# A change to a kernel

A Trainium2 kernel in raw Bass. Each change is traced through the code before it is run; then its result is given, and at the end why.

## The inputs

The reference program's inputs, by name, type and shape:

~~~text
L0_attn_x: float32 [8, 512, 128]
L0_attn_W_qkv: float32 [128, 384]
L0_ffn_gate_weight: float32 [32, 128]
L0_ffn_e_score_correction_bias: float32 [32]
L0_ffn_experts_gate_up: float32 [32, 128, 128]
L0_ffn_experts_down: float32 [32, 128, 64]
L0_ffn_shared_gate_w: float32 [128, 128]
L0_ffn_shared_up_w: float32 [128, 128]
L0_ffn_shared_down_w: float32 [128, 128]
L1_attn_q_w: float32 [128, 128]
L1_attn_q_b: float32 [128]
L1_attn_k_w: float32 [128, 128]
L1_attn_k_b: float32 [128]
L1_attn_v_w: float32 [128, 128]
L1_attn_v_b: float32 [128]
L1_attn_o_w: float32 [128, 128]
L1_attn_o_b: float32 [128]
L1_attn_qn_scale: float32 [128]
L1_attn_kn_scale: float32 [128]
L1_ffn_w_gate: int32 [384, 128]
L1_ffn_w_up: int32 [384, 128]
L1_ffn_w_down: int32 [128, 384]
~~~

## The kernel

This version passes the check below. Parts that the changes do not touch are left out, as marked.

~~~python
from contextlib import ExitStack
import concourse.bass as bass
from concourse import mybir
F32 = mybir.dt.float32
F32R = mybir.dt.float32r
BF16 = mybir.dt.bfloat16
U32 = mybir.dt.uint32
I32 = mybir.dt.int32
ALU = mybir.AluOpType
ACT = mybir.ActivationFunctionType
AX = mybir.AxisListType
P = 128
NB = 8
T = 512
NT = T // P
H = 16
HD = P // H
HG = 4
NG = H // HG
CT = P // HG
PARTS = 3
QKR = PARTS * PARTS * HD
QKP = 96
MXR = QKP + PARTS
UN = 2
NU = NG * NT * (HG // UN)
PSLOTS = 4
NE = NG * NT
E = 32
EI = 64
# ... lines 31 to 40 left out
S1_N = H * NT
FB = 3
V_AT, Q_AT, K_AT = 17, 20, 23
MT_AT = (40, 5)
OT_AT = (26, 42, 58, 10)
SUM_AT, STATS_AT, NORM_AT = 11, 12, 15
LOOP_U = 8
LOOP_U1 = 16
V1_AT, RMS_AT, SCALE_AT = 2, 16, 18
# ... lines 50 to 55 stand in the diff
BANK = {t: i % FB for i, t in enumerate(TURNS)}
def exists(turn, b):
    if not isinstance(b, int):
        return True
    first, last = {"q": (0, NB - 2), "k": (0, NB - 2), "v": (0, NB - 1), "max0": (0, NB - 1),
                   "o3": (2, NB)}.get(turn, (0, NB - 1) if isinstance(turn, int) else (1, NB))
    return first <= b <= last
def turn_before(turn, b):
    order = TURNS[:TURNS.index(turn)]
# ... lines 65 to 75 left out
def layernorm_buffers(ctx, nc, name):
    def sb(n, shape):
        return ctx.enter_context(nc.sbuf_tensor(f"{name}_{n}", shape, F32))
    def sem(n):
        return ctx.enter_context(nc.semaphore(f"{name}_{n}"))
    return {"st": sb("st", [P, NT, 6]), "mv": sb("mv", [P, NT, 2]), "ve": sb("ve", [P, NT]),
            "rstd": sb("rstd", [P, NT]), "gate": sb("gate", [P, 1]),
            "dve": sem("ln_dve"), "pool": sem("ln_pool"), "x_done": sem("x_done")}
# ... lines 84 to 105 left out
def split_in_parts(eng, ops, src, rest, parts, k, split, parts_done, zero=None):
    def copy(dst, a):
        if zero is None:
            return ops.tensor_copy(dst, a)
        return ops.tensor_tensor(dst, a, zero, ALU.add)
    copy(parts[:, 0, :], src).then_inc(split, 1)
    eng.wait_ge(split, 3 * k + 1)
    ops.tensor_tensor(rest, src, parts[:, 0, :], ALU.subtract).then_inc(split, 1)
    eng.wait_ge(split, 3 * k + 2)
    copy(parts[:, 1, :], rest).then_inc(split, 1)
    eng.wait_ge(split, 3 * k + 3)
    ops.tensor_tensor(parts[:, 2, :], rest, parts[:, 1, :], ALU.subtract).then_inc(parts_done, 1)
# ... lines 118 to 129 left out
def attention0(nc, g, x_t, w_qkv, load_more, more_in):
    X, ident = g["X"], g["ident"]
    scratch = [[nc.dram_tensor(f"parts_{n}{i}", [5, P, T], BF16).ap() for i in range(2)] for n in "qk"]
    with ExitStack() as ctx:
        def sb(name, shape, dt=F32):
            return ctx.enter_context(nc.sbuf_tensor("a0_" + name, shape, dt))
        def sem(name):
            return ctx.enter_context(nc.semaphore("a0_" + name))
        w = sb("w", [P, 3, P])
        xt = [sb(f"xt{i}", [P, T]) for i in range(2)]
        qk = sb("qk", [P, 2, T])
        rest = sb("rest", [P, 2, T])
        parts = sb("parts", [P, 2, PARTS, T], BF16)
        qs = [sb(f"qs{i}", [P, H, T], BF16) for i in range(2)]
        ks = [sb(f"ks{i}", [P, H, T], BF16) for i in range(2)]
        va = [sb(f"va{i}", [P, NT, H, CT]) for i in range(2)]
        prob = sb("prob", [P, PSLOTS, UN, T])
        osb = sb("osb", [P, 2, T])
        nmax = sb("nmax", [P, H, NT])
        mrest = sb("mrest", [HH * NT, P])
        mparts = sb("mparts", [HH * NT, PARTS, P], BF16)
        rec = sb("rec", [P, NT, HG])
        att = sb("att", [P, NT, P])
        ln = layernorm_buffers(ctx, nc, "a0")
        ps_s = ctx.enter_context(nc.psum_tensor("a0_ps_s", [P, 2, UN, T], F32))
        ps_f = ctx.enter_context(nc.psum_tensor("a0_ps_f", [P, FB, T], F32))
        ps_o = ctx.enter_context(nc.psum_tensor("a0_ps_o", [P, T], F32))
        w_in, x_in, xt_in = sem("w_in"), g["x_in"], [sem(f"xt_in{i}") for i in range(2)]
        cleared = sem("cleared")
        q_done, k_done, v_done = sem("q_done"), sem("k_done"), sem("v_done")
        q_taken, k_taken, v_taken = sem("q_taken"), sem("k_taken"), sem("v_taken")
        split, parts_done = sem("split"), sem("parts_done")
        parts_out, fill_in, max_in = sem("parts_out"), sem("fill_in"), sem("max_in")
        stack_in = [sem(f"stack_in{i}") for i in range(NG)]
        s1_done, max_done = sem("s1_done"), sem("max_done")
        mt_done, mt_chain, mt_split, mt_parts = (sem(f"mt_{n}") for n in ("done", "chain", "split", "parts"))
        s2_done, exp_done, pv_done = sem("s2_done"), sem("exp_done"), sem("pv_done")
        o_taken, ot_done, rec_done, att_done, sum_done = (
            sem(n) for n in ("o_taken", "ot_done", "rec_done", "att_done", "sum_done"))
        S2_C, EXP_C, PV_C, O_C, OT_C, ATT_C = NU, 2, PSLOTS // 2, 1, 2, 1
        PARTS_C, OUT_C, MAX_C = 2, 3 * 16, PARTS * 16
        block = ctx.enter_context(nc.Block())
        @block.sync
        def _(sp):
            def load_xt(b, p):
                sp.dma_start(xt[p][:, :], x_t[:, bass.ds(b * T, T)]).then_inc(xt_in[p], 16)
            def parts_to_dram(b, p):
                for n, seg in ((0, 0), (1, 0), (1, 1)):
                    if seg == 0:
                        sp.wait_ge(parts_done, 2 * b + n + 1 + PARTS_C)
                    dst = scratch[n][p].rearrange("r p t -> p r t")
                    if seg == 0:
                        sp.dma_start(dst[:, 0:PARTS, :], parts[:, n, :, :]).then_inc(parts_out, 16)
                    else:
                        sp.dma_start(dst[:, PARTS:5, :], parts[:, n, 0:2, :]).then_inc(parts_out, 16)
            def stack(b, p, grp, before=False):
                if before:
                    sp.wait_ge(s2_done, NU * (b - 2) + (grp + 1) * (NU // NG) + S2_C)
                for n, dst in ((0, qs), (1, ks)):
                    src = scratch[n][p]
                    src = bass.AP(tensor=src.tensor, offset=grp * HG * T,
                                  ap=[[n * HD * H * T, PARTS], [H * T, PARTS * HD], [1, HG * T]])
                    sp.dma_start(dst[p][0:QKR, grp * HG:(grp + 1) * HG, :], src).then_inc(stack_in[grp], 16)
            def max_rows(b, p, half_no):
                sp.wait_ge(mt_parts, 2 * b + half_no + 1)
                for r in range(PARTS):
                    sp.dma_start(qs[p][QKP + r:QKP + r + 1, half_no * HH:(half_no + 1) * HH, :],
                                 mparts[:, r, :]).then_inc(max_in, 16)
            def step(b, p, qk_on, front, back):
                if back:
                    max_rows(b, p, 1)
                if front and back:
                    stack(b + 1, 1 - p, NG - 1, True)
                if qk_on:
                    sp.wait_ge(v_done, b + 1)
                    load_xt(b + 2, p)
                    parts_to_dram(b + 2, p)
                if front:
                    max_rows(b + 1, 1 - p, 0)
                if qk_on:
                    sp.wait_ge(parts_out, 48 * (b + 3) + OUT_C)
                    for grp in range(NG - 1):
                        stack(b + 2, p, grp, True)
            load_xt(0, 0)
            sp.dma_start(w[:, :, :], w_qkv.rearrange("d (a c) -> d a c", a=3)).then_inc(w_in, 16)
            load_xt(1, 1)
            for i in range(2):
                for dst, value, r0, r1 in ((qs, 0, QKR, QKP), (ks, 0, QKR, QKP), (ks, 1, QKP, MXR)):
                    src = bass.AP(tensor=g["fill"].tensor, offset=value * H * T, ap=[[0, r1 - r0], [1, H * T]])
                    sp.dma_start(dst[i][r0:r1, :, :], src).then_inc(fill_in, 16)
            parts_to_dram(0, 0)
            sp.wait_ge(parts_out, 48 + OUT_C)
            for grp in range(NG):
                stack(0, 0, grp)
            sp.dma_start(X[:, :, :, :], g["x"].rearrange("b (k p) d -> p b k d", p=P)).then_inc(x_in, 16)
            parts_to_dram(1, 1)
            max_rows(0, 0, 0)
            sp.wait_ge(parts_out, 96 + OUT_C)
            for grp in range(NG - 1):
                stack(1, 1, grp)
            load_more(sp)
            with sp.Fori(0, (NB - 2) // 2) as i:
                step(2 * i, 0, True, True, True)
# ... lines 233 to 239 stand in the diff
                act.wait_ge(ready, value)
                nc.scalar.activation(dst, src, ACT.Copy).then_inc(done, 1)
            def take_v(b, p):
                take(va[p][:, :, :, 0:HD],
                     ps_f[:, BANK["v"], :].rearrange("p (k h d) -> p k h d", k=NT, h=H), v_done, b + 1, v_taken)
            def take_qk(b, n):
                act.wait_ge(parts_done, 2 * b + n - 1 + PARTS_C)
                take(qk[:, n, :], ps_f[:, BANK["qk"[n]], :], (q_done, k_done)[n], b + 1, (q_taken, k_taken)[n])
# ... lines 248 to 270 left out
            act.wait_ge(cleared, 4)
# ... lines 272 to 276 left out
        def _(pe):
# ... lines 278 to 280 left out
            pe.wait_ge(w_in, 16)
# ... lines 282 to 291 left out
            def qk_product(b, p, n):
                pe.wait_ge(xt_in[p], 8 * (b - p) + 16)
                nc.tensor.matmul(ps_f[:, BANK["qk"[n]], :], w[:, n, :], xt[p][:, :], start=True,
                                 stop=True).then_inc((q_done, k_done)[n], 1)
            def s1(b, p, n):
                h, qt = n // NT, n % NT
                if n % (S1_N // NG) == 0:
                    pe.wait_ge(stack_in[h // HG], 32 * (b + 1))
                nc.tensor.matmul(ps_f[:, BANK[n], :], qs[p][0:QKP, h, qt * P:(qt + 1) * P], ks[p][0:QKP, h, :],
                                 start=True, stop=True).then_inc(s1_done, 1)
            def free_bank(b, t):
# ... lines 303 to 306 left out
                if isinstance(t, int):
                    pe.wait_ge(max_done, S1_N * b + t + 1)
                elif t in "qk":
# ... lines 310 to 316 left out
            def take_turn(b, p, t, qk_on, front, back, tail):
                if isinstance(t, int):
# ... lines 319 to 325 left out
                elif t in "qk":
                    if qk_on:
                        free_bank(b, t)
                        qk_product(b + 1, 1 - p, "qk".index(t))
# ... lines 330 to 344 left out
            def s2(b, p, u):
# ... lines 346 to 349 left out
                for i in range(UN):
                    h = grp * HG + pair * UN + i
                    mm = nc.tensor.matmul(ps_s[:, u % 2, i, :], ks[p][0:MXR, h, kt * P:(kt + 1) * P],
                                          qs[p][0:MXR, h, :], start=True, stop=True)
                mm.then_inc(s2_done, 1)
            def pv(b, p, e):
# ... lines 356 to 361 left out
                for j in range(HG):
                    mm = nc.tensor.matmul(ps_o[j * CT:(j + 1) * CT, :], va[p][:, kt, grp * HG + j, :],
# ... lines 364 to 391 left out
            pe.wait_ge(fill_in, 6 * 16)
# ... lines 393 to 397 left out
        def _(dve):
            dve.sem_inc(max_in, MAX_C)
            dve.sem_inc(att_done, ATT_C)
            for i in range(2):
                nc.vector.memset(va[i][:, :, :, HD + 1:CT], 0.0).then_inc(cleared, 1)
                nc.vector.memset(va[i][:, :, :, HD:HD + 1], 1.0).then_inc(cleared, 1)
# ... lines 404 to 407 left out
            def split_max(b, half_no):
                k = 2 * b + half_no
                src = ps_f[0:HH * NT, BANK[f"max{half_no}"], 0:P]
                dve.wait_ge(max_in, MAX_C * k + MAX_C)
                dve.wait_ge(mt_done, k + 1)
                nc.vector.tensor_copy(mparts[:, 0, :], src).then_inc(mt_chain, 1)
                dve.wait_ge(mt_chain, 2 * k + 1)
                nc.vector.tensor_tensor(mrest[:, :], src, mparts[:, 0, :], ALU.subtract).then_inc(mt_split, 1)
# ... lines 416 to 420 left out
            def divide(b, grp):
                o = ps_f[:, BANK[f"o{grp}"], :].rearrange("p (k j c) -> p k j c", k=NT, c=CT)
                dve.wait_ge(ot_done, NG * b + grp + 1 + OT_C)
                dve.wait_ge(att_done, NG * b + grp + ATT_C)
                nc.vector.reciprocal(rec[:, :, :], o[:, :, :, HD]).then_inc(rec_done, 1)
                dve.wait_ge(rec_done, NG * b + grp + 1)
                dst = att[:, :, grp * HG * HD:(grp + 1) * HG * HD].rearrange("p k (j c) -> p k j c", c=HD)
                nc.vector.tensor_tensor(dst, o[:, :, :, 0:HD],
                                        rec[:, :, :].unsqueeze(3).broadcast_to([P, NT, HG, HD]),
# ... lines 430 to 436 left out
            def units(b, p, u0, u1, qk_on, front, back, tail):
                if isinstance(b, int) and b == 0:
                    dve.wait_ge(x_in, 16)
                for u in range(u0, u1):
                    for second in range(2):
                        for t in turns_of(u, second):
# ... lines 443 to 456 left out
                            if front and isinstance(t, int):
                                reduce_max(b + 1, t)
            for n in range(2):
                dve.wait_ge((q_taken, k_taken)[n], 1)
                split_in_parts(dve, nc.vector, qk[:, n, :], rest[:, n, :], parts[:, n, :, :], n, split, parts_done)
# ... lines 462 to 467 left out
        def _(pool):
            pool.sem_inc(parts_done, PARTS_C)
            pool.sem_inc(parts_out, OUT_C)
            def split_qk(b, n):
                pool.wait_ge(parts_out, OUT_C * b + OUT_C)
                pool.wait_ge((q_taken, k_taken)[n], b + 1)
                split_in_parts(pool, nc.gpsimd, qk[:, n, :], rest[:, n, :], parts[:, n, :, :], 2 * b + n, split,
                               parts_done, g["zero"][:, :].broadcast_to([P, T]))
            def units(b, p, u0, u1, qk_on, front, back, tail):
                if u0 == 0 and tail:
                    layernorm_pool(nc, pool, g, ln, b - 1)
                if u1 == NU and qk_on:
                    split_qk(b + 2, 0)
# ... lines 481 to 487 stand in the diff
        def sb(name, shape, dt=F32):
# ... lines 489 to 501 stand in the diff
        ms = sb("ms", [P, NT])
        rr = sb("rr", [P, NT])
        xrt = sb("xrt", [P, T])
        turned = sb("turned", [P, 2, T])
        att_t = sb("att_t", [P, T])
        xt = [sb(f"xt{i}", [P, T]) for i in range(2)]
        qk = sb("qk", [P, 2, T])
        rest = sb("rest", [P, T])
        parts = sb("parts", [P, 2, PARTS, T], BF16)
        qs = [sb(f"qs{i}", [P, H, T], BF16) for i in range(2)]
        ks = [sb(f"ks{i}", [P, H, T], BF16) for i in range(2)]
        va = [sb(f"va{i}", [P, NT, H, CT]) for i in range(2)]
        prob = sb("prob", [P, PSLOTS, UN, T])
        osb = sb("osb", [P, 2, T])
        rec = sb("rec", [P, NT, HG])
        att = sb("att", [P, NT, P])
        ln = layernorm_buffers(ctx, nc, "a1")
        ps_s = ctx.enter_context(nc.psum_tensor("a1_ps_s", [P, 2, UN, T], F32))
# ... lines 520 to 548 stand in the diff
                        sp.wait_ge(parts_done, 2 * b + n + 1 + PARTS_C)
                    dst = scratch[n][p].rearrange("r p t -> p r t")
                    if seg == 0:
                        sp.dma_start(dst[:, 0:PARTS, :], parts[:, n, :, :]).then_inc(parts_out, 16)
                    else:
# ... lines 554 to 565 stand in the diff
                    stack(b + 1, 1 - p)
                if qk_on:
                    parts_to_dram(b + 2, p)
# ... lines 569 to 579 stand in the diff
                step(2 * i + 1, 1, True, True)
            step(NB - 2, 0, False, True)
        @block.scalar
        def _(act):
            def take(dst, src, ready, value, done):
                act.wait_ge(ready, value)
                nc.scalar.activation(dst, src, ACT.Copy).then_inc(done, 1)
            def take_o(b, grp):
                act.wait_ge(ot_done, NG * b + grp - 1 + OT_C)
                take(osb[:, grp % 2, :], ps_o[:, :], pv_done, NE * b + NT * (grp + 1) + PV_C, o_taken)
            def units(b, p, u0, u1, qk_on, front, back, tail):
                for u in range(u0, u1):
                    if back:
# ... lines 593 to 595 left out
                        nc.scalar.activation(prob[:, u % PSLOTS, :, :], ps_s[:, u % 2, :, :], ACT.Sigmoid,
                                             scale=float(HD) ** -0.5).then_inc(exp_done, 1)
# ... lines 598 to 604 left out
        def _(pe):
# ... lines 606 to 608 left out
            pe.wait_ge(w_scaled, 2)
# ... lines 610 to 615 left out
            def front_use(b, p, k, v_too):
# ... lines 617 to 621 left out
                        pe.wait_ge(v_taken, b)
                if k >= 2:
                    pe.wait_ge(f_taken, FN * b + max(k - 1, 2))
                if k < 2:
                    src = (xb, xr)[k]
                    for kt in range(NT):
                        mm = nc.tensor.transpose(ps_f[:, k, kt * P:(kt + 1) * P], src[:, kt, :], g["ident"][:, :])
                else:
                    mm = nc.tensor.matmul(ps_f[:, k % 2, :], w[:, k - 2, :], xrt[:, :], start=True, stop=True)
# ... lines 631 to 638 stand in the diff
                    mm = nc.tensor.matmul(ps_s[:, u % 2, i, :], ks[p][0:QKP, h, kt * P:(kt + 1) * P],
                                          qs[p][0:QKP, h, :], start=True, stop=True)
                mm.then_inc(s2_done, 1)
            def pv(b, p, e):
                grp, kt = e // NT, e % NT
                if e == 0:
                    pe.wait_ge(v_taken, b + 1)
                if kt == 0:
                    pe.wait_ge(o_taken, NG * b + grp + O_C)
                pe.wait_ge(exp_done, NU * b + 2 * e + 2 + EXP_C)
                for j in range(HG):
                    mm = nc.tensor.matmul(ps_o[j * CT:(j + 1) * CT, :], va[p][:, kt, grp * HG + j, :],
# ... lines 651 to 681 left out
            def units(b, p, u0, u1, qk_on, front, back, tail):
                for u in range(u0, u1):
# ... lines 684 to 687 left out
                    if u % 2 == 1 and (back if u > 1 else tail):
                        pv(*((b, p, u // 2 - 1) if u > 1 else (b - 1, 1 - p, NE - 1)))
                    if u % 8 == TURN_AT and (back if u > 8 else tail):
                        turn_o(*((b, u // 8 - 1) if u > 8 else (b - 1, NG - 1)))
                    if u == ALL_AT and tail:
                        turn_all(b - 1)
                    if u == PROJECT_AT and tail:
                        project(b - 1)
                    if u == X_AT and tail:
# ... lines 697 to 702 stand in the diff
            turn_all(NB - 1)
            project(NB - 1)
            pe.wait_ge(y_taken, NB + Y_C)
            turn_x_next(NB - 1, NG * NB + ATT_C)
        @block.vector
        def _(dve):
            dve.sem_inc(y_taken, Y_C)
# ... lines 710 to 719 stand in the diff
            def rms(b):
                c = 4 * b
                nc.vector.tensor_copy(xb[:, :, :], X[:, b, :, :]).then_inc(x_step, 1)
                dve.wait_ge(x_step, c + 1)
                nc.vector.tensor_tensor(xr[:, :, :], xb[:, :, :], xb[:, :, :], ALU.mult).then_inc(x_step, 1)
                dve.wait_ge(x_step, c + 2)
                nc.vector.tensor_reduce(ms[:, :], xr[:, :, :], AX.X, ALU.add).then_inc(x_step, 1)
                dve.wait_ge(x_step, c + 3)
                nc.vector.tensor_scalar(ms[:, :], ms[:, :], 1.0 / P, RMS_EPS, ALU.mult, ALU.add).then_inc(x_step, 1)
# ... lines 729 to 732 left out
            def take_front(b, p, k):
# ... lines 734 to 738 left out
                if k % 2 == 0:
                    dve.wait_ge(parts_done, 2 * b + n - 1 + PARTS_C)
                    dve.wait_ge(rope_done, 2 * b + n + R_C)
                nc.vector.scalar_tensor_tensor(turned[:, k % 2, :], ps_f[:, k % 2, :], bqk[:, k - 2:k - 1],
                                               (cos, sin)[k % 2][:, :], ALU.add, ALU.mult).then_inc(f_taken, 1)
                if k % 2:
                    dve.wait_ge(f_taken, FN * b + k + 1)
                    nc.vector.tensor_tensor(qk[:, n, :], turned[:, 0, :], turned[:, 1, :],
                                            ALU.add).then_inc(rope_done, 1)
            def take_v(b, p):
                if not isinstance(b, int) or b >= 2:
                    dve.wait_ge(pv_done, NE * (b - 1) + PV_C)
                dve.wait_ge(v_done, b + 1)
                nc.vector.tensor_tensor(va[p][:, :, :, 0:HD],
                                        ps_f[:, 1, :].rearrange("p (k h d) -> p k h d", k=NT, h=H),
                                        vb[:, :].rearrange("p (h d) -> p h d", h=H).unsqueeze(1).broadcast_to(
                                            [P, NT, H, HD]), ALU.add).then_inc(v_taken, 1)
            def divide(b, grp):
                o = ps_t[:, :, :].rearrange("p k (j c) -> p k j c", c=CT)
                dve.wait_ge(ot_done, NG * b + grp + 1 + OT_C)
                nc.vector.tensor_scalar_add(rec[:, :, :], o[:, :, :, HD], RENORM_EPS).then_inc(rec_done, 1)
# ... lines 760 to 762 left out
                dst = att[:, :, grp * HG * HD:(grp + 1) * HG * HD].rearrange("p k (j c) -> p k j c", c=HD)
                nc.vector.tensor_tensor(dst, o[:, :, :, 0:HD],
                                        rec[:, :, :].unsqueeze(3).broadcast_to([P, NT, HG, HD]),
                                        ALU.mult).then_inc(att_done, 1)
            def take_all(b):
                dve.wait_ge(at_done, b + 1)
                nc.vector.tensor_copy(att_t[:, :], ps_t[:, :, :]).then_inc(at_taken, 1)
            def add_x(b):
                dve.wait_ge(y_done, b + 1)
                nc.vector.tensor_tensor(att[:, :, :], ps_t[:, :, :],
                                        ob[:, :].unsqueeze(1).broadcast_to([P, NT, P]), ALU.add).then_inc(y_taken, 1)
                dve.wait_ge(y_taken, b + 1 + Y_C)
# ... lines 775 to 780 stand in the diff
                nc.vector.memset(ln["gate"][:, :], 0.0)
                nc.vector.tensor_copy(xn[:, :, :], X[:, b, :, :]).then_inc(xn_done, 1)
            def part_x(b):
                src = ps_t[:, :, :].rearrange("p k d -> p (k d)")
                dve.wait_ge(x_turned, b + 1)
                nc.vector.memset(ln["gate"][:, :], 0.0)
                nc.vector.tensor_copy(xh[:, b, :], src).then_inc(x_hi, 1)
                dve.wait_ge(x_hi, b + 1)
                nc.vector.tensor_tensor(xl[:, b, :], src, xh[:, b, :], ALU.subtract).then_inc(x_parted, 1)
            def units(b, p, u0, u1, qk_on, front, back, tail):
                if isinstance(b, int) and b == 0 and u0 == 0:
                    prepare_ffn_weights(nc, dve, ff)
                for u in range(u0, u1):
# ... lines 794 to 800 left out
                        add_x(b - 1)
                    if u == NORM1_AT and tail:
                        norm(b - 1)
                    if u == X_AT and tail:
                        part_x(b - 1)
                    if u == RMS_AT and qk_on:
                        rms(b + 2)
                    if u == SCALE_AT and qk_on:
# ... lines 809 to 814 stand in the diff
            add_x(NB - 1)
            norm(NB - 1)
            part_x(NB - 1)
        @block.gpsimd
        def _(pool):
            pool.sem_inc(parts_done, PARTS_C)
            pool.sem_inc(parts_out, OUT_C)
            def split_qk(b, n):
                pool.wait_ge(parts_out, OUT_C * b + OUT_C)
                pool.wait_ge(rope_done, 2 * b + n + 1 + R_C)
                split_in_parts(pool, nc.gpsimd, qk[:, n, :], rest[:, :], parts[:, n, :, :], 2 * b + n, split,
                               parts_done, g["zero"][:, :].broadcast_to([P, T]))
            def units(b, p, u0, u1, qk_on, front, back, tail):
                if u0 == 0 and tail:
                    layernorm_pool(nc, pool, g, ln, b - 1)
# ... lines 830 to 837 stand in the diff
    def sb(name, shape):
        return ctx.enter_context(nc.sbuf_tensor("g_" + name, shape, F32))
    def sem(name):
        return ctx.enter_context(nc.semaphore(name))
    return {"X": sb("X", [P, NB, NT, P]), "ident": sb("ident", [P, P]), "eps": sb("eps", [P, NT]),
            "neg_half": sb("neg_half", [P, NT]), "zero": sb("zero", [P, 1]), "x": x, "fill": fill, "ident_in": ident_in,
            "x_in": sem("x_in"), "x_out": sem("x_out"), "consts_in": sem("consts_in"), "consts": sem("consts")}
def setup(nc, g):
# ... lines 846 to 855 left out
def turn_x_and_route(nc, g, r, ctx, xh, xl, weights, gate):
    X, exp_logits = g["X"], g["exp_logits"]
    xt = ctx.enter_context(nc.sbuf_tensor("moe_xt", [P, NB, T], F32))
    ps = ctx.enter_context(nc.psum_tensor("moe_ps_x", [P, 2, T], F32))
    ps_l0 = ctx.enter_context(nc.psum_tensor("moe_ps_l0", [P, T], F32))
    ps_l = ctx.enter_context(nc.psum_tensor("moe_ps_l", [P, 2 * T // E, E], F32))
    turned, copied, x_hi, w_hi, parted, logits, exp_done = (
        ctx.enter_context(nc.semaphore("moe_" + n))
        for n in ("turned", "copied", "x_hi", "w_hi", "parted", "logits", "exp_done"))
    W_POOL, X_POOL = (1, 2), range(5)
    with nc.Block() as block:
# ... lines 867 to 882 left out
        def _(act):
            def weight_hi(n):
                nc.scalar.activation(weights[n][1][:, :, :], weights[n][0][:, :, :], ACT.Copy).then_inc(w_hi, 1)
            def x_part(b):
                act.wait_ge(copied, b + 1)
                nc.scalar.activation(xh[:, b, :], xt[:, b, :], ACT.Copy).then_inc(x_hi, 1)
# ... lines 889 to 901 left out
        def _(dve):
# ... lines 903 to 913 left out
            for b in range(NB):
                if b not in X_POOL:
                    dve.wait_ge(x_hi, b + 1)
                    nc.vector.tensor_tensor(xl[:, b, :], xt[:, b, :], xh[:, b, :], ALU.subtract).then_inc(parted, 1)
        @block.gpsimd
        def _(pool):
# ... lines 920 to 923 left out
            for b in X_POOL:
                pool.wait_ge(x_hi, b + 1)
                nc.gpsimd.tensor_tensor(xl[:, b, :], xt[:, b, :], xh[:, b, :], ALU.subtract).then_inc(parted, 1)
def router_buffers(ctx, nc, g):
    def sb(name, shape, dt=F32):
        return ctx.enter_context(nc.sbuf_tensor("r_" + name, shape, dt))
    r = {n: sb(n, shape) for n, shape in (
# ... lines 931 to 934 left out
    r["cpart"] = sb("cpart", [P, NT, PARTS, E], BF16)
    r["identb"] = sb("identb", [P, P], BF16)
    r["vec"] = ctx.enter_context(nc.semaphore("r_vec"))
# ... lines 938 to 940 left out
def route_step(nc, dve, g, r, b, k):
# ... lines 942 to 960 left out
    if not (isinstance(b, int) and b == 0 and k == 0):
        dve.wait_ge(vec, STEPS * b + k)
    if k == 0:
        v.memset(r["carrier"][:, :], 0.0)
        ins = v.tensor_scalar(e1[:, :, :], g["exp_logits"][:, bass.ds(b * NT, NT), :], 1.0, None, ALU.add)
# ... lines 966 to 1013 left out
def feed_forward(nc, g, name, n_un, xh, xl, wg, wu, wd, routed=None, out=None):
    with ExitStack() as ctx:
        def sb(n, shape, dt=F32):
            return ctx.enter_context(nc.sbuf_tensor(f"{name}_{n}", shape, dt))
        def sem(n):
            return ctx.enter_context(nc.semaphore(f"{name}_{n}"))
# ... lines 1020 to 1034 left out
        ps = ctx.enter_context(nc.psum_tensor(f"{name}_ps", [P, 8, T], F32))
        ps_g, ps_u, ps_d, ps_t = ps[:, 0:RG, :], ps[:, RG:2 * RG, :], ps[:, 6, :], ps[:, 7, :]
        if routed:
            r, sel = routed
            ct = sb("ct", [PARTS * E, T], BF16)
            ps_c = ps[:, 4:6, :]
            ps_ct = ps[0:PARTS * E, 7, :].bitcast(BF16)
        g_done, u_done, c_done, silu_done, prod_done, hid_done, hh_done, hl_done, d_done, d_taken = (
            sem(n) for n in ("g_done", "u_done", "c_done", "silu_done", "prod_done", "hid_done", "hh_done",
                             "hl_done", "d_done", "d_taken"))
        t_done, t_taken, ct_turned, ct_taken = (sem(n) for n in ("t_done", "t_taken", "ct_turned", "ct_taken"))
# ... lines 1046 to 1056 left out
        def at(b, j, delay=0):
            back, j = -((j - delay) // n_un), (j - delay) % n_un
            if isinstance(b, int) and not 0 <= b - back < NB:
# ... lines 1060 to 1074 left out
        def routes(b):
            return routed and not (isinstance(b, int) and b + 1 >= NB)
        block = ctx.enter_context(nc.Block())
        if out is not None:
            @block.sync
            def _(sp):
                rows = out.rearrange("b (k p) d -> p b k d", p=P)
                with sp.Fori(0, NB) as b:
                    sp.wait_ge(ln["x_done"], b + 2)
                    sp.dma_start(rows[:, bass.ds(b, 1), :, :], X[:, bass.ds(b, 1), :, :]).then_inc(g["x_out"], 16)
                sp.wait_ge(g["x_out"], 16 * NB)
        @block.tensor
        def _(pe):
# ... lines 1088 to 1093 left out
            def unit(b, j):
                n = n_un * b + j
                x_parts = (xh[:, b, :], xl[:, b, :])
# ... lines 1097 to 1117 left out
            def turn(b):
                pe.wait_ge(d_taken, b + 1 + C)
                pe.wait_ge(t_taken, b + C)
                if routed:
                    pe.wait_ge(ct_taken, min(b + 2, NB) if isinstance(b, int) else b + 2)
# ... lines 1123 to 1125 left out
            def turn_ct(b):
                pe.wait_ge(r["vec"], STEPS * (b + 1))
                if not isinstance(b, int) or b >= 2:
# ... lines 1129 to 1169 left out
        def _(dve):
# ... lines 1171 to 1174 left out
            def unit(b, j):
# ... lines 1176 to 1178 left out
                dst, src = hid[:, hid_at(j), :], (gated[:, j % 2, :], ps_u[:, bank(j), :])
                if j < n_c:
                    nc.vector.tensor_tensor(prod[:, j % 2, :], *src, ALU.mult).then_inc(prod_done, 1)
# ... lines 1182 to 1186 left out
                else:
                    dve.wait_ge(hl_done, n - since(j, hid_at) + 1 + C)
                    nc.vector.tensor_tensor(dst, *src, ALU.mult).then_inc(prod_done, 1)
                    dve.wait_ge(prod_done, n + 1 + C)
                    nc.vector.memset(ln["gate"][:, :], 0.0).then_inc(hid_done, 1)
            def copy_ct(b):
                if not isinstance(b, int) or b > 0:
# ... lines 1194 to 1231 left out
def prepare_ffn_weights(nc, dve, ff):
    done, w, n = ff["done"], ff["w"], 0
    dve.wait_ge(ff["in"], 16 * len(ff["weights"]))
    for _, ints, hi, lo in ff["weights"]:
        nc.vector.tensor_copy(w[:, :, :], ints[:, :, :]).then_inc(done, 1)
        dve.wait_ge(done, n + 1)
        nc.vector.tensor_scalar(w[:, :, :], w[:, :, :], WEIGHT_SCALE, None, ALU.mult).then_inc(done, 1)
        dve.wait_ge(done, n + 2)
        nc.vector.tensor_copy(hi[:, :, :], w[:, :, :]).then_inc(done, 1)
        dve.wait_ge(done, n + 3)
        nc.vector.tensor_tensor(lo[:, :, :], w[:, :, :], hi[:, :, :], ALU.subtract).then_inc(done, 1)
        n += 4
        dve.wait_ge(done, n)
def program(nc, ident, fill, iota, sel, x, x_t, w_qkv, gate_t, bias, wg, wu, wd, w1, b1, v_b, o_b, qn, kn, cos, sin,
# ... lines 1246 to 1251 stand in the diff
                return ctx.enter_context(nc.sbuf_tensor(name, shape, dt))
            raw = [sb(f"moe_w{n}", [P, FF, P]) for n in "gud"]
            sel_sb = sb("moe_sel", [PARTS * E, NPAIR, P], BF16)
            gate_sb = sb("router_gate", [P, E])
            g["bias"], g["iota"] = sb("moe_bias", [P, E]), sb("moe_iota", [P, E])
            moe_in = part.enter_context(nc.semaphore("moe_in"))
            def load_moe(sp):
                for dst, src in zip(raw + [sel_sb], (wg, wu, wd, sel)):
                    sp.dma_start(dst[:, :, :], src).then_inc(moe_in, 16)
                sp.dma_start(gate_sb[:, :], gate_t).then_inc(moe_in, 16)
# ... lines 1262 to 1268 stand in the diff
            g["exp_logits"] = sb("moe_exp", [P, NB * NT, E])
            r = router_buffers(part, nc, g)
            with ExitStack() as turning:
                turn_x_and_route(nc, g, r, turning, xh, xl, weights, gate_sb)
            feed_forward(nc, g, "moe", FF, xh, xl, *(w[1:] for w in weights),
                         routed=(r, sel_sb))
        with ExitStack() as part:
            def sb(name, shape, dt=F32):
                return part.enter_context(nc.sbuf_tensor(name, shape, dt))
            shape = [P, NH3, P]
            ff = {"in": part.enter_context(nc.semaphore("ff_in")), "done": part.enter_context(nc.semaphore("ff_done")),
                  "w": sb("ff_w", shape),
# ... lines 1281 to 1287 stand in the diff
    r = {}
    r["ident"] = np.eye(P, dtype=np.float32)
    r["fill"] = np.stack([np.zeros(H * T), np.ones(H * T)]).astype("bfloat16")
    r["iota"] = np.arange(E, dtype=np.float32)
    sel = np.zeros((PARTS, E, NPAIR, P), np.float32)
    for j in range(NPAIR):
        sel[:, 2 * j, j, :EI] = 1
        sel[:, 2 * j + 1, j, EI:] = 1
    r["sel"] = sel.reshape(PARTS * E, NPAIR, P).astype("bfloat16")
    x = np.asarray(i["L0_attn_x"])
    r["x"] = x
    r["x_t"] = np.ascontiguousarray(x.reshape(NB * T, P).T)
    dims, heads = np.divmod(np.arange(P), H)
    order = heads * HD + dims
    turned = heads * HD + (dims ^ 1)
    w = np.asarray(i["L0_attn_W_qkv"])
    r["w_qkv"] = np.ascontiguousarray(np.concatenate([w[:, :P][:, order], w[:, P:2 * P][:, order], w[:, 2 * P:]], 1))
# ... lines 1305 to 1307 left out
    for n, (a, shared_w) in {"wg": (gu[:, :EI], i["L0_ffn_shared_gate_w"]),
                             "wu": (gu[:, EI:], i["L0_ffn_shared_up_w"])}.items():
        rows = np.concatenate([a.reshape(E * EI, P), np.asarray(shared_w)], 0)
        r[n] = np.ascontiguousarray(rows.T.reshape(P, FF, P))
# ... lines 1312 to 1315 left out
    r["w1"] = np.ascontiguousarray(np.stack([q[:, order], q[:, turned], k[:, order], k[:, turned], v, o], 1))
    qb, kb = np.asarray(i["L1_attn_q_b"]), np.asarray(i["L1_attn_k_b"])
    r["b1"] = np.ascontiguousarray(np.stack([qb[order], qb[turned], kb[order], kb[turned]], 1))
    r["v_b"], r["o_b"] = np.asarray(i["L1_attn_v_b"]), np.asarray(i["L1_attn_o_b"])
    r["qn"] = np.asarray(i["L1_attn_qn_scale"]).reshape(P, 1)
    r["kn"] = np.asarray(i["L1_attn_kn_scale"]).reshape(P, 1)
    inv = (1.0 / np.float32(10000.0) ** (np.arange(0, HD, 2, dtype=np.float32) / np.float32(HD))).astype(np.float32)
    freq = inv[dims % (HD // 2)][:, None] * np.arange(T, dtype=np.float32)[None, :]
    r["cos"] = np.cos(freq).astype(np.float32)
    r["sin"] = (np.sin(freq) * np.where(dims % 2, 1, -1)[:, None]).astype(np.float32)
# ... lines 1326 to 1329 left out
def kernel(**inputs):
# ... lines 1331 to 1335 left out
    for name, a in layouts(inputs).items():
        arrays[f"in_{name}"] = a
        args.append(nc.dram_tensor(f"in_{name}", a.shape, _mybir.dt.from_np(a.dtype), kind="ExternalInput").ap())
# ... lines 1339 to 1342 left out
~~~

## The check

Each version is built for the chip and then run in the instruction-level simulator with its race detector on. The run must end, and the outputs must be finite and agree with the reference within bounds. A version can fail by a data race, a semaphore race, a deadlock, NaN or inf, wrong values, a read of memory that it has not written, or a refusal by the build. The simulator fills memory that was never written with NaN and refuses most reads of bytes that still belong to an earlier tile. The race detector takes semaphore waits and drains, with what follows from them, as order. Queue order serves between TensorE's matmuls and transposes, except in the row-tile case below; on another engine it does not order a compute instruction's write after an earlier compute instruction's read, whatever the distance. It also counts as data races, when nothing orders them, two engines on one PSUM bank and 32-partition quadrant, reads included; two matmuls from different row tiles of one tiling mode into one bank and quadrant; and two Pool instructions in which different Q7 cores both read or both write the same 16 partitions, the cores being counted from each operand's start partition. A wait on an engine's compute instruction covers its earlier compute instructions. Most reads of SBUF or PSUM bytes last written under another tensor's name are refused, padding included.

## Change 1, to the kernel above

~~~diff
--- before.py
+++ after.py
@@ -50,6 +50,8 @@
 FRONT_AT = (17, 19, 21, 23, 25, 27)
 TURN_AT, ALL_AT, PROJECT_AT, NORM1_AT, X_AT = 4, 6, 8, 11, 14
 HH = H // 2
+ATT1_SHAPES = {"w": [P, 6, P], "bqk": [P, 4], "norm_scale": [P, 2], "vb": [P, P], "ob": [P, P], "cos": [P, T],
+               "sin": [P, T]}
 GUEST_AT = {"v": V_AT, "q": Q_AT, "k": K_AT, "max0": MT_AT[0], "max1": MT_AT[1],
             "o0": OT_AT[0], "o1": OT_AT[1], "o2": OT_AT[2], "o3": OT_AT[3]}
 TURNS = [t for n in range(S1_N) for t in [g for g, at in GUEST_AT.items() if at == n] + [n]]
@@ -233,7 +235,7 @@
                 step(2 * i + 1, 1, True, True, True)
             step(NB - 2, 0, False, True, True)
             step(NB - 1, 1, False, False, True)
-            sp.wait_ge(*more_in)
+            more_in(sp)
         @block.scalar
         def _(act):
             def take(dst, src, ready, value, done):
@@ -481,7 +483,7 @@
                     split_qk(b + 2, 1)
             walk(pool, units)
             layernorm_pool(nc, pool, g, ln, NB - 1)
-def attention1(nc, g, w_all, b_qk, v_b, o_b, qn, kn, cos_t, sin_t, xh, xl, ff):
+def attention1(nc, g, c, xh, xl, ff):
     X, ident = g["X"], g["ident"]
     scratch = [[nc.dram_tensor(f"parts1_{n}{i}", [5, P, T], BF16).ap() for i in range(2)] for n in "qk"]
     with ExitStack() as ctx:
@@ -489,13 +491,7 @@
             return ctx.enter_context(nc.sbuf_tensor("a1_" + name, shape, dt))
         def sem(name):
             return ctx.enter_context(nc.semaphore("a1_" + name))
-        w = sb("w", [P, 6, P])
-        bqk = sb("bqk", [P, 4])
-        norm_scale = sb("norm_scale", [P, 2])
-        vb = sb("vb", [P, P])
-        ob = sb("ob", [P, P])
-        cos = sb("cos", [P, T])
-        sin = sb("sin", [P, T])
+        w, bqk, norm_scale, vb, ob, cos, sin = (c[n] for n in ATT1_SHAPES)
         xb = sb("xb", [P, NT, P])
         xn = sb("xn", [P, NT, P])
         xr = sb("xr", [P, NT, P])
@@ -520,29 +516,23 @@
         ps_f = ctx.enter_context(nc.psum_tensor("a1_ps_f", [P, 2, T], F32))
         ps_o = ctx.enter_context(nc.psum_tensor("a1_ps_o", [P, T], F32))
         ps_t = ctx.enter_context(nc.psum_tensor("a1_ps_t", [P, NT, P], F32))
-        w_in, w_scaled, cleared = sem("w_in"), sem("w_scaled"), sem("cleared")
+        fill_in, w_scaled, cleared = sem("fill_in"), sem("w_scaled"), sem("cleared")
         x_step, x_pow, xr_done = sem("x_step"), sem("x_pow"), sem("xr_done")
         f_done, f_taken, rope_step, rope_done = sem("f_done"), sem("f_taken"), sem("rope_step"), sem("rope_done")
         v_done, v_taken, split, parts_done = sem("v_done"), sem("v_taken"), sem("split"), sem("parts_done")
-        parts_out, stack_in = sem("parts_out"), [sem(f"stack_in{i}") for i in range(2)]
+        parts_out, stack_in = sem("parts_out"), [[sem(f"stack_in{i}{j}") for j in range(NG)] for i in range(2)]
         at_done, at_taken, y_done, y_taken = sem("at_done"), sem("at_taken"), sem("y_done"), sem("y_taken")
         xn_done, x_turned, x_hi, x_parted = sem("xn_done"), sem("x_turned"), sem("x_hi"), sem("x_parted")
         s2_done, exp_done, pv_done = sem("s2_done"), sem("exp_done"), sem("pv_done")
         o_taken, ot_done, rec_done, att_done, sum_done = (
             sem(n) for n in ("o_taken", "ot_done", "rec_done", "att_done", "sum_done"))
         S2_C, EXP_C, PV_C, O_C, OT_C, ATT_C = NU, 2, PSLOTS // 2, 1, 2, 1
-        FILL = 2 * 16
         PARTS_C, OUT_C = 2, 3 * 16
         FN = 6
         Y_C, R_C, XP_C = 1, 1, 1
         block = ctx.enter_context(nc.Block())
         @block.sync
         def _(sp):
-            for dst, src in ((w[:, :, :], w_all), (bqk[:, :], b_qk), (norm_scale[:, 0:1], qn), (norm_scale[:, 1:2], kn),
-                             (vb[:, :], bass.AP(tensor=v_b.tensor, offset=0, ap=[[0, P], [1, P]])),
-                             (ob[:, :], bass.AP(tensor=o_b.tensor, offset=0, ap=[[0, P], [1, P]])),
-                             (cos[:, :], cos_t), (sin[:, :], sin_t)):
-                sp.dma_start(dst, src).then_inc(w_in, 16)
             def parts_to_dram(b, p):
                 for n, seg in ((0, 0), (1, 0), (1, 1)):
                     if seg == 0:
@@ -554,12 +544,12 @@
                         sp.dma_start(dst[:, PARTS:5, :], parts[:, n, 0:2, :]).then_inc(parts_out, 16)
             def stack(b, p):
                 sp.wait_ge(parts_out, 48 * (b + 1) + OUT_C)
-                for n, dst in ((0, qs), (1, ks)):
-                    src = scratch[n][p]
-                    rows = PARTS * HD
-                    src = bass.AP(tensor=src.tensor, offset=0,
-                                  ap=[[n * HD * H * T, PARTS], [H * T, rows], [1, H * T]])
-                    sp.dma_start(dst[p][0:QKR, :, :], src).then_inc(stack_in[p], 16)
+                for grp in range(NG):
+                    for n, dst in ((0, qs), (1, ks)):
+                        src = scratch[n][p]
+                        src = bass.AP(tensor=src.tensor, offset=grp * HG * T,
+                                      ap=[[n * HD * H * T, PARTS], [H * T, PARTS * HD], [1, HG * T]])
+                        sp.dma_start(dst[p][0:QKR, grp * HG:(grp + 1) * HG, :], src).then_inc(stack_in[p][grp], 16)
             def step(b, p, qk_on, front):
                 if front:
                     sp.wait_ge(s2_done, NU * b + S2_C)
@@ -569,11 +559,11 @@
             for i in range(2):
                 for dst in (qs, ks):
                     src = bass.AP(tensor=g["fill"].tensor, offset=0, ap=[[0, QKP - QKR], [1, H * T]])
-                    sp.dma_start(dst[i][QKR:QKP, :, :], src).then_inc(stack_in[i], 16)
+                    sp.dma_start(dst[i][QKR:QKP, :, :], src).then_inc(fill_in, 16)
+            parts_to_dram(0, 0)
+            stack(0, 0)
             for src, ints, _, _ in ff["weights"]:
                 sp.dma_start(ints[:, :, :], src).then_inc(ff["in"], 16)
-            parts_to_dram(0, 0)
-            stack(0, 0)
             parts_to_dram(1, 1)
             with sp.Fori(0, (NB - 2) // 2) as i:
                 step(2 * i, 0, True, True)
@@ -631,8 +621,8 @@
                 mm.then_inc(f_done, 1)
             def s2(b, p, u):
                 grp, kt, pair = u // (2 * NT), u // 2 % NT, u % 2
-                if u == 0:
-                    pe.wait_ge(stack_in[p], 16 * (b - p) + 32 + FILL)
+                if u % (2 * NT) == 0:
+                    pe.wait_ge(stack_in[p][grp], 16 * (b - p) + 32)
                 pe.wait_ge(exp_done, NU * b + u - 1 + EXP_C)
                 for i in range(UN):
                     h = grp * HG + pair * UN + i
@@ -697,6 +687,7 @@
                         turn_x_next(b - 1, NG * b + 1 + ATT_C)
                     if u in FRONT_AT and qk_on:
                         front_use(b + 2, p, FRONT_AT.index(u), front)
+            pe.wait_ge(fill_in, 4 * 16)
             walk(pe, units, LOOP_U1, True)
             pv(NB - 1, 1, NE - 1)
             turn_o(NB - 1, NG - 1)
@@ -710,10 +701,6 @@
             dve.sem_inc(x_parted, XP_C)
             dve.sem_inc(rope_done, R_C)
             dve.sem_inc(att_done, ATT_C)
-            for i in range(2):
-                nc.vector.memset(va[i][:, :, :, HD + 1:CT], 0.0).then_inc(cleared, 1)
-                nc.vector.memset(va[i][:, :, :, HD:HD + 1], 1.0).then_inc(cleared, 1)
-            dve.wait_ge(w_in, 8 * 16)
             for n in range(2):
                 nc.vector.tensor_scalar(w[:, 2 * n:2 * n + 2, :], w[:, 2 * n:2 * n + 2, :], norm_scale[:, n:n + 1],
                                         None, ALU.mult).then_inc(w_scaled, 1)
@@ -775,6 +762,9 @@
                 nc.vector.tensor_tensor(att[:, :, :], att[:, :, :], X[:, b, :, :], ALU.add).then_inc(sum_done, 1)
                 dve.wait_ge(sum_done, b + 1)
                 layernorm_stats(nc, dve, ln, b, att)
+            def split_first(n):
+                dve.wait_ge(rope_done, n + 1 + R_C)
+                split_in_parts(dve, nc.vector, qk[:, n, :], rest[:, :], parts[:, n, :, :], n, split, parts_done)
             def norm(b):
                 layernorm_apply(nc, dve, g, ln, b, att)
                 dve.wait_ge(ln["x_done"], b + 1)
@@ -809,6 +799,12 @@
                         scale_x(b + 2)
                     if u in FRONT_AT and qk_on:
                         take_front(b + 2, p, FRONT_AT.index(u))
+                        if isinstance(b, int) and b == -2 and u in FRONT_AT[3::2]:
+                            split_first(FRONT_AT.index(u) // 2 - 1)
+                if isinstance(b, int) and b == -2:
+                    for i in range(2):
+                        nc.vector.memset(va[i][:, :, :, HD + 1:CT], 0.0).then_inc(cleared, 1)
+                        nc.vector.memset(va[i][:, :, :, HD:HD + 1], 1.0).then_inc(cleared, 1)
             walk(dve, units, LOOP_U1, True)
             divide(NB - 1, NG - 1)
             take_all(NB - 1)
@@ -830,8 +826,9 @@
                 if u1 == NU and qk_on:
                     pool.wait_ge(x_step, 4 * (b + 3))
                     nc.gpsimd.tensor_tensor(rr[:, :], ms[:, :], g["neg_half"][:, :], ALU.pow).then_inc(x_pow, 1)
-                    split_qk(b + 2, 0)
-                    split_qk(b + 2, 1)
+                    if not isinstance(b, int) or b > -2:
+                        split_qk(b + 2, 0)
+                        split_qk(b + 2, 1)
             walk(pool, units, LOOP_U1, True)
             layernorm_pool(nc, pool, g, ln, NB - 1)
 def shared(ctx, nc, x, ident_in, fill):
@@ -1246,6 +1243,8 @@
             fg, fu, fd, out):
     with ExitStack() as ctx:
         g = shared(ctx, nc, x, ident, fill)
+        c1 = {n: ctx.enter_context(nc.sbuf_tensor("a1_" + n, shape, F32)) for n, shape in ATT1_SHAPES.items()}
+        c1_in = ctx.enter_context(nc.semaphore("a1_in"))
         setup(nc, g)
         with ExitStack() as part:
             def sb(name, shape, dt=F32, ctx=part):
@@ -1262,7 +1261,20 @@
                 for dst, src in ((g["bias"], bias), (g["iota"], iota)):
                     sp.dma_start(dst[:, :], bass.AP(tensor=src.tensor, offset=0,
                                                     ap=[[0, P], [1, E]])).then_inc(moe_in, 16)
-            attention0(nc, g, x_t, w_qkv, load_moe, (moe_in, 7 * 16))
+            def load_attention1(sp):
+                for dst, src in ((c1["w"][:, :, :], w1), (c1["bqk"][:, :], b1), (c1["cos"][:, :], cos),
+                                 (c1["sin"][:, :], sin), (c1["norm_scale"][:, 0:1], qn),
+                                 (c1["norm_scale"][:, 1:2], kn),
+                                 (c1["vb"][:, :], bass.AP(tensor=v_b.tensor, offset=0, ap=[[0, P], [1, P]])),
+                                 (c1["ob"][:, :], bass.AP(tensor=o_b.tensor, offset=0, ap=[[0, P], [1, P]]))):
+                    sp.dma_start(dst, src).then_inc(c1_in, 16)
+            def load_more(sp):
+                load_moe(sp)
+                load_attention1(sp)
+            def all_in(sp):
+                sp.wait_ge(moe_in, 7 * 16)
+                sp.wait_ge(c1_in, 8 * 16)
+            attention0(nc, g, x_t, w_qkv, load_more, all_in)
             weights = [(w, sb(f"moe_hi{n}", [P, FF, P], F32R), sb(f"moe_lo{n}", [P, FF, P], F32R))
                        for n, w in enumerate(raw)]
             xh, xl = sb("moe_xh", [P, NB, T], F32R), sb("moe_xl", [P, NB, T], F32R)
@@ -1281,7 +1293,7 @@
                   "weights": [(src, sb("ff_i" + n, shape, I32), sb("ff_whi" + n, shape, F32R),
                                sb("ff_wlo" + n, shape, F32R)) for n, src in (("g", fg), ("u", fu), ("d", fd))]}
             xh, xl = sb("ff_xh", [P, NB, T], F32R), sb("ff_xl", [P, NB, T], F32R)
-            attention1(nc, g, w1, b1, v_b, o_b, qn, kn, cos, sin, xh, xl, ff)
+            attention1(nc, g, c1, xh, xl, ff)
             feed_forward(nc, g, "ff", NH3, xh, xl, *(w[2:] for w in ff["weights"]), out=out)
 def layouts(i):
     import numpy as np
~~~

### Trace

1. The hunks, in order.
 - `ATT1_SHAPES`: new table of seven SBUF constants.
 - attention0 tail: `more_in(sp)` replaces one wait.
 - attention1 signature and buffers: the constants come from `c`.
 - attention1 semaphores: `w_in` goes, `fill_in` comes, `stack_in` becomes 2 x NG, `FILL` goes.
 - SP: constant loads leave; `stack` becomes four group copies per tensor; fill counts on `fill_in`; stack(0) is issued before the ffn weights.
 - PE: `s2` waits once per group; `fill_in` is waited on before the walk.
 - DVE: the memsets of `va` move after pass b = -2; the `w_in` wait goes; `split_first` is new.
 - Pool: the splits of batch 0 go.
 - program: `c1`, `c1_in`, `load_attention1`, `all_in`.

2. Space. `c1` adds 3072 + 16 + 8 + 512 + 512 + 2048 + 2048 = 8216 bytes per partition during attention0 and the MoE part. The visible attention0 buffers come to about 126 KB: `qs` and `ks` 65536, `va` 16384, `prob` 16384, `parts` 6144, and the rest smaller. `X` adds 16384. The MoE raw tensors depend on FF, whose line is left out. The known part is far below 208 KiB. The MoE total cannot be formed, so no refusal is shown.

3. Are the constants present when first read? `load_attention1` issues w, bqk, cos, sin, two halves of norm_scale, vb and ob: 8 DMAs, 128 increments. `sp.wait_ge(c1_in, 8 * 16)` needs all of them before SP leaves attention0's block. The MoE loads use the same handover with `7 * 16`. The names `a1_w` and so on stay allocated in the outer context, so the bytes keep one owner. The DVE scaling still signals `w_scaled`, on which PE waits. This closes.

4. Fill. Four DMAs give `fill_in` 64, and PE waits for `4 * 16` before any `s2`. Rows 72:96 of both `qs` and `ks` are covered. SP issues them first and without a wait, so PE is not blocked for ever.

5. DVE split of batch 0. FRONT_AT[3::2] is (23, 27), with indices 3 and 5. `FRONT_AT.index(u) // 2 - 1` gives 0 and 1. `split_first(0)` waits for rope_done 2, which is R_C plus one. For k = 0 the split waits are 1, 2, 3; for k = 1 they are 4, 5, 6. `rest` is shared: its rewrite at k = 1 follows wait split >= 4, met by a DVE instruction later than the last subtract of k = 0, so that read is covered.

6. Can Pool and DVE increments of `split` mix? Pool's first split is now batch 1, k = 2, waiting for 7, 8, 9. It first needs parts_out `48 * 1 + 48 = 96`, which needs batch 0's three stores, which need parts_done 3 and 4 from DVE. The DVE increments are therefore ordered first, and `rest` and `parts` are handed over the same way. For `parts_done`, DVE's k = 2 use waits for `2*0 + 0 - 1 + 2 = 1`, which only Pool's increment of 2 can meet, so it precedes DVE's own. This closes.

7. `va`. The memsets now follow the b = -2 pass. The printed take_v does not wait on `cleared`; it writes columns 0:HD only. PE's `pe.wait_ge(v_taken, b)` under `front` places v of batch 0 in pass -1, so `pv`'s v_taken wait covers the earlier memsets. A `cleared` wait in PE's left-out prologue is not visible. How walk cuts pass -2 is also left out.

8. Group counts. In `s2`, u % 8 == 0 at u = 0, 8, 16, 24 gives groups 0 to 3. Each sem gets 32 per stack of that parity: b = 0 wants 32, b = 1 (p = 1) wants 32, b = 2 wants 64. The next stack into the same p waits for `NU * b + S2_C`, meaning every s2 of the previous user is done. Destinations and semaphore values close. The source pattern has offset `grp * HG * T` and run HG * T, the same rows attention0 reads.

9. The DRAM source needs the same question: what keeps `parts_to_dram(b + 2, p)` from rewriting `scratch[n][p]` while `stack(b, p)` still reads it? SP waits on no `stack_in`. Formerly PE waited at u = 0 for the whole stack of batch b, and everything PE did later in pass b carried that order. Now group 3's wait sits at u = 24.

10. Follow q with b = 0, p = 0. PE issues `front_use(2, 0, 3, ...)` at u = 23. DVE `take_front(2, 0, 3)` adds the halves and raises rope_done. Pool `split_qk(2, 0)` waits for parts_out 144 (batch 1 stored), rope_done, and x_step 12 from `rms` at u = 16. It then raises parts_done to 7. SP's store for n = 0 waits for `2*2 + 0 + 1 + 2 = 7` and writes rows 0 to 2 of `scratch[0][0]`. Nothing in this chain passes u = 24, so nothing waits for `stack_in[0][3]`.

11. Do other paths reach it? SP's s2_done wait in step(0) is `NU`, which covers no s2 of batch 0. In general it covers batches below b. `parts_out` counts only stores. ACT waits on s2 up to u = 23, group 2. The Trainium skill's DMA page says completion is not FIFO per issuing engine and that two DMAs through one engine are not ordered, so the finish of batch 1's store does not prove that the group 3 load issued before it has finished. The q load of group 3 and the q store of batch 2 touch the same DRAM rows with no order.

12. Is k affected? Its last front use is at u = 27, after PE's wait at u = 24, so `scratch[1][p]` is safe. For q, groups 0 to 2 are waited for at u = 0, 8, 16 and are safe. Only q's group 3 is exposed, and the same holds for each later batch that rewrites a parity. One dependency is left out: the lines of PE's loop calling `s2`. The finding assumes s2(b, p, u) at index u; `pv` at odd u taking e = u // 2 - 1 agrees with that, while one unit of look-ahead would close it.

13. Why attention0's grouping does not share this: there `s1` of batch b runs a pass earlier and waits for all four groups before batch b + 2's q and k are stored.

14. Weighing. Constants, fill, split counts and SBUF reuse close. The one open hazard is the DRAM write-after-read on `scratch[0][p]`: numerically harmless in most timings, but unordered, which a race detector reports. The forecast is a data race at the store of q parts of batch 2 against the group 3 load of batch 0. The left-out `s2` call and how the detector treats one DMA queue keep some doubt.

Verdict before the run: it fails with a data race (chance of passing: 36 in 100).

### Result

The version passed the check.

## Why change 1 passed

A near version failed with a semaphore race:

~~~text
SemaphoreRace: SP (I-6708) increments semaphore 187:a1_stack_in0 from 32 to 48 and is not ordered after PE (I-7437)'s wait for it >= 32, which can be met by SP (I-6673) (incremented it to 16), SP (I-6674) (incremented it to 32) and also by SP (I-6674) (incremented it to 32) and this update: on hardware the wait may pass after either.
~~~

From that version to this one:

~~~diff
--- before.py
+++ after.py
@@ -521,5 +521,5 @@
         f_done, f_taken, rope_step, rope_done = sem("f_done"), sem("f_taken"), sem("rope_step"), sem("rope_done")
         v_done, v_taken, split, parts_done = sem("v_done"), sem("v_taken"), sem("split"), sem("parts_done")
-        parts_out, stack_in = sem("parts_out"), [sem(f"stack_in{i}") for i in range(NG)]
+        parts_out, stack_in = sem("parts_out"), [[sem(f"stack_in{i}{j}") for j in range(NG)] for i in range(2)]
         at_done, at_taken, y_done, y_taken = sem("at_done"), sem("at_taken"), sem("y_done"), sem("y_taken")
         xn_done, x_turned, x_hi, x_parted = sem("xn_done"), sem("x_turned"), sem("x_hi"), sem("x_parted")
@@ -550,5 +550,5 @@
                         src = bass.AP(tensor=src.tensor, offset=grp * HG * T,
                                       ap=[[n * HD * H * T, PARTS], [H * T, PARTS * HD], [1, HG * T]])
-                        sp.dma_start(dst[p][0:QKR, grp * HG:(grp + 1) * HG, :], src).then_inc(stack_in[grp], 16)
+                        sp.dma_start(dst[p][0:QKR, grp * HG:(grp + 1) * HG, :], src).then_inc(stack_in[p][grp], 16)
             def step(b, p, qk_on, front):
                 if front:
@@ -623,5 +623,5 @@
                 grp, kt, pair = u // (2 * NT), u // 2 % NT, u % 2
                 if u % (2 * NT) == 0:
-                    pe.wait_ge(stack_in[grp], 32 * (b + 1))
+                    pe.wait_ge(stack_in[p][grp], 16 * (b - p) + 32)
                 pe.wait_ge(exp_done, NU * b + u - 1 + EXP_C)
                 for i in range(UN):
~~~

Each `stack_in[p][grp]` now gets 32 per batch of one parity. Batch 0 brings `stack_in[0][0]` to 32. Its next increment is in `stack(2, 0)`, issued in step(1) after `sp.wait_ge(s2_done, NU * b + S2_C)`. That wait covers every `s2` of batch 0, and so PE's wait for 32.

The near version used `stack_in[grp]` for both parities. There `stack(1, 1)` is issued in step(0), where the same line asks only for `NU` and covers no `s2` of batch 0. Its first copy raises `a1_stack_in0` from 32 to 48 (I-6708), ordered neither after PE's wait (I-7437) nor after the increments that the wait counted, so that it too can meet the wait, as the message says.

The DRAM reuse that the trace suspected is also ordered. Before batch 2 is stored to `scratch[0][0]`, `stack(1, 1)` waits `48 * (b + 1) + OUT_C` = 144, which needs all of batch 1's stores. They were issued on SP after `stack(0, 0)`. Within one ring, that is one queue of one DMA engine, a later packet's write comes after an earlier packet's read. The Trainium skill's DMA page agrees: the stores have 128 partitions outermost, so k = 16, and each engine's writes for them follow its earlier reads on that queue. Not run on a chip.

The trace in hindsight. Step 11 went wrong: "the finish of batch 1's store does not prove that the group 3 load issued before it has finished". It took the warning that completion is not FIFO as general. That warning concerns a later DMA on few engines after one on many. Here the order is reversed: the group load has outer dims 3 and 72, so k = 3, while every later parts store has 128 outermost on both sides and uses all 16 engines.

Step 11 also said "`parts_out` counts only stores"; it saw that the group 3 load was issued before batch 1's store, but gave that order no weight. The printed order `stack(0, 0)`, `parts_to_dram(1, 1)`, then in step(0) the wait in `stack(1, 1)` before `parts_to_dram(2, 0)` closes it. Step 14 therefore had no race left. Step 8 reached the right semaphore values, but did not name the race that the parity index prevents. Step 12's exposed q group 3 falls with step 11.

To carry over. When one semaphore wait is split by group, check that each semaphore's next increment follows the consumer's wait for the previous value or the increments that wait counted. Before calling a DMA reuse unordered, check whether a full-count wait on a later 16-engine DMA of the same queue already covers the earlier load's reads.
